# # Reworking the tail of the DLRM tower kernel: paired Gram products in every bank, the second-to-last tile's first-layer bias and Relu moved onto ScalarE, and its second layer moved earlier

A Trainium2 kernel in raw Bass, reviewed for correctness before it was run.

## The reference

~~~python
import numpy as np
import jax
import jax.numpy as jnp
def _softmax(x, axis=-1):
    return jax.nn.softmax(x, axis=axis)
def _gelu(x):
    return jax.nn.gelu(x, approximate=True)
def _silu(x):
    return jax.nn.silu(x)
def _sigmoid(x):
    return jax.nn.sigmoid(x)
def _layernorm(x, axis=-1, eps=1e-05):
    m = jnp.mean(x, axis=axis, keepdims=True)
    v = jnp.var(x, axis=axis, keepdims=True)
    return (x - m) / jnp.sqrt(v + eps)
def _scatter_add(tgt, idx, src, axis=0):
    return tgt.at[idx].add(src)
def _segment_sum(src, seg, n):
    return jax.ops.segment_sum(src, seg, n)
kernel_name = 'mk_dlrm_tower_d1_rec_r8_b9d384'
def setup_inputs(seed: int=0):
    np.random.seed(seed)
    _w = jnp.asarray
    def _rec_inputs():
        import jax
        import jax.numpy as jnp
        _tk = jax.random.key(seed)
        dense_ctx = jax.random.normal(jax.random.fold_in(_tk, 190), (2048, 16), jnp.float32)
        ids = jnp.stack([jax.random.randint(jax.random.fold_in(_tk, 200 + f), (2048,), 0, v, jnp.int32) for f, v in enumerate([1250, 12500, 1000, 1250, 1000, 1000, 1000, 1250, 1000, 1000, 1250, 1250, 12500, 12500, 1000, 12500, 12500, 1250, 1000, 12500, 1250, 12500, 12500, 1250, 1000, 1250, 1000, 1000, 1250, 1000, 1000, 1250])], axis=1)
        tbl_0 = 0.05 * jax.random.normal(jax.random.fold_in(_tk, 500 + 0), (1250, 256), jnp.float32)
        tbl_1 = 0.05 * jax.random.normal(jax.random.fold_in(_tk, 500 + 1), (12500, 256), jnp.float32)
        tbl_2 = 0.05 * jax.random.normal(jax.random.fold_in(_tk, 500 + 2), (1000, 256), jnp.float32)
        tbl_3 = 0.05 * jax.random.normal(jax.random.fold_in(_tk, 500 + 3), (1250, 256), jnp.float32)
        tbl_4 = 0.05 * jax.random.normal(jax.random.fold_in(_tk, 500 + 4), (1000, 256), jnp.float32)
        tbl_5 = 0.05 * jax.random.normal(jax.random.fold_in(_tk, 500 + 5), (1000, 256), jnp.float32)
        tbl_6 = 0.05 * jax.random.normal(jax.random.fold_in(_tk, 500 + 6), (1000, 256), jnp.float32)
        tbl_7 = 0.05 * jax.random.normal(jax.random.fold_in(_tk, 500 + 7), (1250, 256), jnp.float32)
        tbl_8 = 0.05 * jax.random.normal(jax.random.fold_in(_tk, 500 + 8), (1000, 256), jnp.float32)
        tbl_9 = 0.05 * jax.random.normal(jax.random.fold_in(_tk, 500 + 9), (1000, 256), jnp.float32)
        tbl_10 = 0.05 * jax.random.normal(jax.random.fold_in(_tk, 500 + 10), (1250, 256), jnp.float32)
        tbl_11 = 0.05 * jax.random.normal(jax.random.fold_in(_tk, 500 + 11), (1250, 256), jnp.float32)
        tbl_12 = 0.05 * jax.random.normal(jax.random.fold_in(_tk, 500 + 12), (12500, 256), jnp.float32)
        tbl_13 = 0.05 * jax.random.normal(jax.random.fold_in(_tk, 500 + 13), (12500, 256), jnp.float32)
        tbl_14 = 0.05 * jax.random.normal(jax.random.fold_in(_tk, 500 + 14), (1000, 256), jnp.float32)
        tbl_15 = 0.05 * jax.random.normal(jax.random.fold_in(_tk, 500 + 15), (12500, 256), jnp.float32)
        tbl_16 = 0.05 * jax.random.normal(jax.random.fold_in(_tk, 500 + 16), (12500, 256), jnp.float32)
        tbl_17 = 0.05 * jax.random.normal(jax.random.fold_in(_tk, 500 + 17), (1250, 256), jnp.float32)
        tbl_18 = 0.05 * jax.random.normal(jax.random.fold_in(_tk, 500 + 18), (1000, 256), jnp.float32)
        tbl_19 = 0.05 * jax.random.normal(jax.random.fold_in(_tk, 500 + 19), (12500, 256), jnp.float32)
        tbl_20 = 0.05 * jax.random.normal(jax.random.fold_in(_tk, 500 + 20), (1250, 256), jnp.float32)
        tbl_21 = 0.05 * jax.random.normal(jax.random.fold_in(_tk, 500 + 21), (12500, 256), jnp.float32)
        tbl_22 = 0.05 * jax.random.normal(jax.random.fold_in(_tk, 500 + 22), (12500, 256), jnp.float32)
        tbl_23 = 0.05 * jax.random.normal(jax.random.fold_in(_tk, 500 + 23), (1250, 256), jnp.float32)
        tbl_24 = 0.05 * jax.random.normal(jax.random.fold_in(_tk, 500 + 24), (1000, 256), jnp.float32)
        tbl_25 = 0.05 * jax.random.normal(jax.random.fold_in(_tk, 500 + 25), (1250, 256), jnp.float32)
        tbl_26 = 0.05 * jax.random.normal(jax.random.fold_in(_tk, 500 + 26), (1000, 256), jnp.float32)
        tbl_27 = 0.05 * jax.random.normal(jax.random.fold_in(_tk, 500 + 27), (1000, 256), jnp.float32)
        tbl_28 = 0.05 * jax.random.normal(jax.random.fold_in(_tk, 500 + 28), (1250, 256), jnp.float32)
        tbl_29 = 0.05 * jax.random.normal(jax.random.fold_in(_tk, 500 + 29), (1000, 256), jnp.float32)
        tbl_30 = 0.05 * jax.random.normal(jax.random.fold_in(_tk, 500 + 30), (1000, 256), jnp.float32)
        tbl_31 = 0.05 * jax.random.normal(jax.random.fold_in(_tk, 500 + 31), (1250, 256), jnp.float32)
        _rk = jax.random.fold_in(_tk, 7)
        W_top1 = 0.0441942 * jax.random.normal(jax.random.fold_in(_tk, 801), (512, 512), jnp.float32)
        W_top2 = 0.0441942 * jax.random.normal(jax.random.fold_in(_tk, 802), (512, 256), jnp.float32)
        W_top3 = 0.0625 * jax.random.normal(jax.random.fold_in(_tk, 803), (256, 1), jnp.float32)
        b_top1 = jnp.zeros((512,), jnp.float32)
        b_top2 = jnp.zeros((256,), jnp.float32)
        return (dense_ctx, ids, tbl_0, tbl_1, tbl_2, tbl_3, tbl_4, tbl_5, tbl_6, tbl_7, tbl_8, tbl_9, tbl_10, tbl_11, tbl_12, tbl_13, tbl_14, tbl_15, tbl_16, tbl_17, tbl_18, tbl_19, tbl_20, tbl_21, tbl_22, tbl_23, tbl_24, tbl_25, tbl_26, tbl_27, tbl_28, tbl_29, tbl_30, tbl_31, W_top1, b_top1, W_top2, b_top2, W_top3)
    dense_ctx, ids, tbl_0, tbl_1, tbl_2, tbl_3, tbl_4, tbl_5, tbl_6, tbl_7, tbl_8, tbl_9, tbl_10, tbl_11, tbl_12, tbl_13, tbl_14, tbl_15, tbl_16, tbl_17, tbl_18, tbl_19, tbl_20, tbl_21, tbl_22, tbl_23, tbl_24, tbl_25, tbl_26, tbl_27, tbl_28, tbl_29, tbl_30, tbl_31, W_top1, b_top1, W_top2, b_top2, W_top3 = _rec_inputs()
    def _L0_rec_setup():
        import jax, jax.numpy as jnp
        import numpy as np
        B, N, D = (1024, 32, 256)
        key = jax.random.key(seed)
        x = jax.random.normal(key, (B, N, D), dtype=jnp.float32)
        return {'x': x}
    _L0_rec_all = _L0_rec_setup()
    _L0_rec_in = {k: v for k, v in _L0_rec_all.items() if k in ()}
    del _L0_rec_all
    return {'dense_ctx': dense_ctx, 'ids': ids, 'tbl_0': tbl_0, 'tbl_1': tbl_1, 'tbl_2': tbl_2, 'tbl_3': tbl_3, 'tbl_4': tbl_4, 'tbl_5': tbl_5, 'tbl_6': tbl_6, 'tbl_7': tbl_7, 'tbl_8': tbl_8, 'tbl_9': tbl_9, 'tbl_10': tbl_10, 'tbl_11': tbl_11, 'tbl_12': tbl_12, 'tbl_13': tbl_13, 'tbl_14': tbl_14, 'tbl_15': tbl_15, 'tbl_16': tbl_16, 'tbl_17': tbl_17, 'tbl_18': tbl_18, 'tbl_19': tbl_19, 'tbl_20': tbl_20, 'tbl_21': tbl_21, 'tbl_22': tbl_22, 'tbl_23': tbl_23, 'tbl_24': tbl_24, 'tbl_25': tbl_25, 'tbl_26': tbl_26, 'tbl_27': tbl_27, 'tbl_28': tbl_28, 'tbl_29': tbl_29, 'tbl_30': tbl_30, 'tbl_31': tbl_31, 'W_top1': W_top1, 'b_top1': b_top1, 'W_top2': W_top2, 'b_top2': b_top2, 'W_top3': W_top3}
def reference(dense_ctx, ids, tbl_0, tbl_1, tbl_2, tbl_3, tbl_4, tbl_5, tbl_6, tbl_7, tbl_8, tbl_9, tbl_10, tbl_11, tbl_12, tbl_13, tbl_14, tbl_15, tbl_16, tbl_17, tbl_18, tbl_19, tbl_20, tbl_21, tbl_22, tbl_23, tbl_24, tbl_25, tbl_26, tbl_27, tbl_28, tbl_29, tbl_30, tbl_31, W_top1, b_top1, W_top2, b_top2, W_top3):
    import jax
    import jax.numpy as jnp
    def _L0_rec_ref(x):
        import jax, jax.numpy as jnp
        import numpy as np
        B, N, D = (1024, 32, 256)
        b, n, d = x.shape
        iu, ju = jnp.triu_indices(n, k=1)
        dots = jnp.einsum('bnd,bmd->bnm', x, x)
        return dots[:, iu, ju]
    e = jnp.stack([tbl_0[ids[:, 0]], tbl_1[ids[:, 1]], tbl_2[ids[:, 2]], tbl_3[ids[:, 3]], tbl_4[ids[:, 4]], tbl_5[ids[:, 5]], tbl_6[ids[:, 6]], tbl_7[ids[:, 7]], tbl_8[ids[:, 8]], tbl_9[ids[:, 9]], tbl_10[ids[:, 10]], tbl_11[ids[:, 11]], tbl_12[ids[:, 12]], tbl_13[ids[:, 13]], tbl_14[ids[:, 14]], tbl_15[ids[:, 15]], tbl_16[ids[:, 16]], tbl_17[ids[:, 17]], tbl_18[ids[:, 18]], tbl_19[ids[:, 19]], tbl_20[ids[:, 20]], tbl_21[ids[:, 21]], tbl_22[ids[:, 22]], tbl_23[ids[:, 23]], tbl_24[ids[:, 24]], tbl_25[ids[:, 25]], tbl_26[ids[:, 26]], tbl_27[ids[:, 27]], tbl_28[ids[:, 28]], tbl_29[ids[:, 29]], tbl_30[ids[:, 30]], tbl_31[ids[:, 31]]], axis=1)
    z = _L0_rec_ref(e)
    z = z.reshape(z.shape[0], -1)
    h = jnp.concatenate([z, dense_ctx], axis=1)
    h = jnp.maximum(h @ W_top1 + b_top1, 0.0)
    h = jnp.maximum(h @ W_top2 + b_top2, 0.0)
    y = h @ W_top3
    return y
_drawn_inputs = setup_inputs
def setup_inputs(seed=0):
    import zlib
    import numpy as np
    out = dict(_drawn_inputs(seed))
    spreads = {'b_top1': (0.0, 0.1), 'b_top2': (0.0, 0.1)}
    factors = {}
    for name, (base, spread) in spreads.items():
        noise = np.random.default_rng([zlib.crc32(name.encode()), seed]).standard_normal(out[name].shape)
        drawn = base * np.exp(spread * noise) if base else spread * noise
        out[name] = jnp.asarray(drawn.astype(out[name].dtype))
    for name, factor in factors.items():
        out[name] = (out[name] * factor).astype(out[name].dtype)
    return out
~~~

## The kernel before

This version passed the check below.

~~~python
from contextlib import ExitStack
import numpy as np
import concourse.bass as bass
import concourse.mybir as mybir
FIELDS = 32
D = 256
P = 128
BATCH = 2048
CONTEXT = 16
HALF = FIELDS // 2
PAIRS = FIELDS * (FIELDS - 1) // 2
CYCLIC = FIELDS * (HALF - 1)
HIDDEN1 = 512
HIDDEN2 = 256
SMALL_ROWS = 1000
EVEN_FIELDS = [2, 4, 5]
ODD_FIELDS = [6, 8, 9]
SMALL_FIELDS = EVEN_FIELDS + ODD_FIELDS
SMALL = len(SMALL_FIELDS)
SLOTS = SMALL_FIELDS + [f for f in range(FIELDS) if f not in SMALL_FIELDS]
TILES = BATCH // P
def pair_order():
    upper = np.zeros((FIELDS, FIELDS), np.int64)
    rows, cols = np.triu_indices(FIELDS, k=1)
    upper[rows, cols] = upper[cols, rows] = np.arange(PAIRS)
    upper = upper[np.ix_(SLOTS, SLOTS)]
    order = [upper[i, (i + k) % FIELDS] for i in range(FIELDS) for k in range(1, HALF)]
    order += [upper[i, i + HALF] for i in range(HALF)]
    order += list(range(PAIRS, PAIRS + CONTEXT))
    return np.array(order)
def dlrm_tower(nc, dense_ctx, ids, small_ids, tables, w1, b1, w2, b2, w3, out):
    fp32 = mybir.dt.float32
    fp32r = mybir.dt.float32r
    int32 = mybir.dt.int32
    ALU = mybir.AluOpType
    ACT = mybir.ActivationFunctionType
    CHUNKS = D // P
    QUADS = P // FIELDS
    GROUPS = P // QUADS
    FEATURES = PAIRS + CONTEXT
    COLS = FIELDS - 1
    KC = FEATURES // P
    M1 = HIDDEN1 // P
    ZROW = FIELDS + HALF
    SUB = 8
    SP = SMALL_ROWS // SUB
    SP_WIDE = SP // 16 * 16
    EVENS = len(EVEN_FIELDS)
    PAIRED = [list(range(f, min(f + 2, FIELDS))) for f in range(SMALL, FIELDS, 2)]
    ODD_PAIRED = [list(range(f, min(f + 2, SMALL))) for f in range(EVENS, SMALL, 2)]
    UNITS = [(0, unit) for unit in PAIRED + ODD_PAIRED]
    BEGIN = [0, len(UNITS)]
    for later in range(1, TILES):
        UNITS += [(later, unit) for unit in PAIRED]
        BEGIN.append(len(UNITS))
    PLACES = 9
    ACT_UNITS = [0, 2, 4, 6, 8, 10, 12]
    RING = 4
    LOOK_AFTER = [2, 5, 8, 11]
    SPLIT_AFTER = [0, 2, 5, 8]
    EARLY_AFTER = [3, 4, 5, 6]
    FIRST_EARLY_AFTER = [0, 1, 2, 3]
    TURN_FEATURES_AFTER = 6
    PLACE_AFTER = 7
    LATE_LAYER1_AFTER = 11
    LAST_FEATURES_AFTER = 2
    PARTS = 8
    GPP = GROUPS // PARTS
    BANK_GROUPS = GROUPS // 2
    HALVES = 2
    WIDE = 2 * COLS
    LAST_BANKS = 4
    LAST_GROUPS = GROUPS // LAST_BANKS
    AT_ONCE = 2
    STEPS = SUB // AT_ONCE
    IDS_RING = 3
    OUTS = 4 * CHUNKS
    LOOKUPS, FIRST = [], {}
    for step in range(-1, TILES):
        FIRST[step] = len(LOOKUPS)
        n = step + 1
        if step == -1:
            LOOKUPS += [(f, 0, 2) for f in range(EVENS)] + [(EVENS, 1, 2)]
        elif n < TILES and n % 2 == 0:
            LOOKUPS += [(f, n, 2) for f in range(EVENS)]
        elif n < TILES:
            LOOKUPS += [(f, n, min(2, TILES - n)) for f in range(EVENS + (n == 1), SMALL)]
    FIRST[TILES] = len(LOOKUPS)
    PRODUCTS = CHUNKS * SUB * 2
    ctx = ExitStack()
    with ctx:
        def sbuf(name, shape, dt=fp32):
            return ctx.enter_context(nc.sbuf_tensor(name, shape, dt))
        def psum(name, shape):
            return ctx.enter_context(nc.psum_tensor(name, shape, fp32))
        def sem(name):
            return ctx.enter_context(nc.semaphore(name))
        row_ids = sbuf("row_ids", [P, TILES, FIELDS], int32)
        ids_across = sbuf("ids_across", [P, IDS_RING, 2 * P], int32)
        row_numbers = sbuf("row_numbers", [SP, SUB], int32)
        sub_row = sbuf("sub_row", [SP, SUB])
        one_hot = [sbuf(f"one_hot{i}", [SP, SUB, 2 * P], fp32r) for i in range(2)]
        with nc.sbuf_tensor("landed", [SP, SMALL, SUB, 2, D], fp32) as landed:
            pass
        small = sbuf("small", [SP, SMALL, SUB, 2, D], fp32r)
        rows = sbuf("rows", [P, PLACES, 2, D])
        turned = sbuf("turned", [P, CHUNKS, P, FIELDS])
        ahead = sbuf("ahead", [P, SMALL, CHUNKS, 2 * P])
        products = sbuf("products", [P, COLS * (ZROW + 1)])
        area = sbuf("area", [P, SUB * D])
        w1_sb = sbuf("w1_sb", [P, KC, HIDDEN1])
        w2_sb = sbuf("w2_sb", [P, M1, HIDDEN2])
        w3_sb = sbuf("w3_sb", [P, HIDDEN2])
        b1_sb = sbuf("b1_sb", [P, M1])
        b2_sb = sbuf("b2_sb", [P, HIDDEN2])
        ident = sbuf("ident", [P, P])
        y_sb = sbuf("y_sb", [P, TILES])
        quad_ps = psum("quad_ps", [P, LAST_BANKS, 512])
        gram_ps = quad_ps[:, 0:2, :]
        turn_ps = [psum(f"turn_ps{i}", [P, 512]) for i in range(RING - 2)] + [quad_ps[:, b, :] for b in (2, 3)]
        look_ps = psum("look_ps", [P, 512])
        top_ps = psum("top_ps", [P, KC * P])
        features = area[:, 0:FEATURES]
        features_t = area[:, FEATURES:2 * FEATURES].rearrange("p (k s) -> p k s", k=KC)
        hidden1 = area[:, 2 * FEATURES:3 * FEATURES].rearrange("p (m s) -> p m s", m=M1)
        last_h1 = [top_ps, turn_ps[0], turn_ps[2], turn_ps[3]]
        last_h2 = look_ps
        late_h1 = look_ps
        late_h2 = turn_ps[1]
        weighted = area[:, 3 * FEATURES:3 * FEATURES + HIDDEN2]
        y_rows = area[0:TILES, 0:P]
        high_ps = [bank[0:SP, 0:AT_ONCE * D].rearrange("p (r d) -> p r d", r=AT_ONCE)
                   for bank in (gram_ps[:, 1, :], top_ps)]
        square = products[:, 0:COLS * ZROW].rearrange("p (i j) -> p i j", j=ZROW)
        last_features_t = products[:, 0:FEATURES].rearrange("p (k s) -> p k s", k=KC)
        last_hidden1 = products[:, FEATURES:2 * FEATURES].rearrange("p (m s) -> p m s", m=M1)
        diagonal = products[:, :].rearrange("p (i k) -> p i k", k=ZROW + 1)
        row_ids_in = [sem(f"row_ids_in{i}") for i in range(2)]
        ids_across_in = [sem(f"ids_across_in{i}") for i in range(IDS_RING)]
        dense_in = sem("dense_in")
        weights_in = sem("weights_in")
        table_in = [sem(f"table_in{i}") for i in range(SMALL)]
        gathered = [sem(f"gathered{i}") for i in range(PLACES)]
        row_numbers_ready = sem("row_numbers_ready")
        ident_zero = sem("ident_zero")
        ident_ready = sem("ident_ready")
        sub_row_ready = sem("sub_row_ready")
        high_copied = sem("high_copied")
        low_parts = sem("low_parts")
        high_ready = sem("high_ready")
        one_hot_made = sem("one_hot_made")
        looked_up = sem("looked_up")
        look_kept = sem("look_kept")
        act_placed = sem("act_placed")
        dve_placed = sem("dve_placed")
        turn_done = sem("turn_done")
        act_kept = sem("act_kept")
        dve_kept = sem("dve_kept")
        gram_done = sem("gram_done")
        last_gram_done = sem("last_gram_done")
        act_aligned = sem("act_aligned")
        dve_aligned = sem("dve_aligned")
        unfolded = sem("unfolded")
        last_wrapped = sem("last_wrapped")
        dve_picked = sem("dve_picked")
        wrapped = sem("wrapped")
        picked = sem("picked")
        ft_done = sem("ft_done")
        ft_kept = sem("ft_kept")
        h1_done = sem("h1_done")
        last_h1_done = sem("last_h1_done")
        h1_kept = sem("h1_kept")
        late_h1_kept = sem("late_h1_kept")
        h2_done = sem("h2_done")
        h2_kept = sem("h2_kept")
        y_done = sem("y_done")
        y_turned = sem("y_turned")
        y_kept = sem("y_kept")
        y_out = sem("y_out")
        PICKS = 3
        LOADED = KC + 4
        def by_act(n):
            return n - BEGIN[UNITS[n][0]] in ACT_UNITS
        def n_act_kept(n):
            return sum(by_act(m) for m in range(n + 1))
        def n_dve_kept(n):
            return sum(not by_act(m) for m in range(n + 1))
        def n_gathered(n):
            return 16 * sum(len(UNITS[m][1]) for m in range(n % PLACES, n + 1, PLACES))
        def n_ids(n):
            return 16 * (n // IDS_RING + 1)
        block = ctx.enter_context(nc.Block())
        @block.sync
        def _(sp):
            def load_ids(n):
                f, t, tiles = LOOKUPS[n]
                if n >= IDS_RING:
                    sp.wait_ge(one_hot_made, n - IDS_RING + 1)
                sp.dma_start(ids_across[:, n % IDS_RING, 0:tiles * P],
                             small_ids[f, t * P:(t + tiles) * P].partition_broadcast(P),
                             ).then_inc(ids_across_in[n % IDS_RING], 16)
            def load_table(i):
                table = tables[i].rearrange("(p r) d -> p r d", r=SUB)
                sp.dma_start(landed[0:SP_WIDE, i, :, 1, :], table[0:SP_WIDE, :, :]).then_inc(table_in[i], 16)
                sp.dma_start(landed[SP_WIDE:SP, i, :, 1, :], table[SP_WIDE:SP, :, :]).then_inc(table_in[i], 16)
            def load_dense(t):
                if t > 0:
                    sp.wait_ge(ft_done, t)
                sp.dma_start(features[:, PAIRS:FEATURES], dense_ctx[t * P:(t + 1) * P, :]).then_inc(dense_in, 16)
            sp.dma_start(row_ids[:, 0, :], ids[:, 0, :]).then_inc(row_ids_in[0], 16)
            load_ids(0)
            load_table(0)
            load_ids(1)
            load_ids(2)
            load_table(1)
            sp.dma_start(row_ids[:, 1:TILES, :], ids[:, 1:TILES, :]).then_inc(row_ids_in[1], 16)
            load_ids(3)
            load_ids(4)
            for i in range(2, SMALL):
                load_table(i)
            load_dense(0)
            sp.dma_start(w2_sb[:, :, :], w2.rearrange("(k p) n -> p k n", p=P)).then_inc(weights_in, 16)
            sp.dma_start(w3_sb[:, :], w3.rearrange("n a -> (a n)").partition_broadcast(P)).then_inc(weights_in, 16)
            sp.dma_start(b1_sb[:, :], b1).then_inc(weights_in, 16)
            sp.dma_start(b2_sb[:, :], b2.partition_broadcast(P)).then_inc(weights_in, 16)
            for c in range(KC):
                sp.dma_start(w1_sb[:, c, :], w1[c * P:(c + 1) * P, :]).then_inc(weights_in, 16)
            load_ids(5)
            for t in range(TILES):
                if t + 2 in FIRST:
                    for n in range(FIRST[t + 1], FIRST[t + 2]):
                        load_ids(n)
                if t + 1 < TILES:
                    load_dense(t + 1)
            sp.wait_ge(y_kept, 1)
            sp.dma_start(out.rearrange("(t p) a -> t (p a)", p=P), y_rows).then_inc(y_out, 16)
            sp.wait_ge(y_out, 16)
        @block.gpsimd
        def _(pool):
            def gather(n):
                t, unit = UNITS[n]
                if n == 0 or n == BEGIN[1]:
                    pool.wait_ge(row_ids_in[t], 16)
                if n >= PLACES:
                    pool.wait_ge(turn_done, n - PLACES + 1)
                for j, f in enumerate(unit):
                    pool.indirect_dma_start(
                        out=rows[:, n % PLACES, j, :], out_offset=None, in_=tables[f],
                        in_offset=bass.IndirectOffsetOnAxis(ap=row_ids[:, t, f:f + 1], axis=0),
                    ).then_inc(gathered[n % PLACES], 16)
            pool.memset(ident[:, :], 0.0).then_inc(ident_zero, 1)
            pool.wait_ge(ident_zero, 1)
            pool.affine_select(out=ident[:, :], in_=ident[:, :], compare_op=ALU.not_equal, fill=1.0,
                               base=0, pattern=[[-1, P]], channel_multiplier=1).then_inc(ident_ready, 1)
            pool.iota(row_numbers[:, :], pattern=[[1, SUB]], base=0,
                      channel_multiplier=SUB).then_inc(row_numbers_ready, 1)
            for n in range(len(UNITS)):
                gather(n)
        @block.tensor
        def _(pe):
            def turn(n):
                _, unit = UNITS[n]
                pe.wait_ge(gathered[n % PLACES], n_gathered(n))
                if n >= RING:
                    if by_act(n - RING):
                        pe.wait_ge(act_kept, n_act_kept(n - RING))
                    else:
                        pe.wait_ge(dve_kept, n_dve_kept(n - RING))
                for c in range(CHUNKS):
                    for j in range(len(unit)):
                        at = (c * len(unit) + j) * P
                        last = pe.transpose(turn_ps[n % RING][:, at:at + P],
                                            rows[:, n % PLACES, j, c * P:(c + 1) * P], ident[:, :])
                last.then_inc(turn_done, 1)
            def look_up(n, first, end):
                f, _, tiles = LOOKUPS[n]
                width = tiles * P
                if first == 0:
                    pe.wait_ge(one_hot_made, n + 1)
                    if n < SMALL:
                        pe.wait_ge(low_parts, (f + 1) * STEPS)
                    if n > 0:
                        pe.wait_ge(look_kept, n)
                for k in range(first, end):
                    c, r, part = k // (2 * SUB), k // 2 % SUB, k % 2
                    last = pe.matmul(look_ps[:, c * width:(c + 1) * width],
                                     small[:, f, r, part, c * P:(c + 1) * P], one_hot[n % 2][:, r, 0:width],
                                     start=(r == 0 and part == 0), stop=(r == SUB - 1 and part == 1))
                if end == PRODUCTS:
                    last.then_inc(looked_up, 1)
            def gram(t, portion):
                if portion == 0:
                    pe.wait_ge(act_kept, n_act_kept(BEGIN[t + 1] - 1))
                    pe.wait_ge(dve_kept, n_dve_kept(BEGIN[t + 1] - 1))
                    pe.wait_ge(act_placed, t + 1)
                    if t > 0:
                        pe.wait_ge(dve_placed, t)
                    if t > 0:
                        pe.wait_ge(unfolded, t)
                if t == 0 and portion == PARTS // 2:
                    pe.wait_ge(low_parts, SMALL * STEPS)
                for g in range(portion * GPP, (portion + 1) * GPP):
                    at = g % BANK_GROUPS * COLS
                    for c in range(CHUNKS):
                        for q in range(QUADS):
                            s = q * FIELDS + g
                            last = pe.matmul(gram_ps[q * FIELDS:(q + 1) * FIELDS, g // BANK_GROUPS, at:at + COLS],
                                             turned[:, c, s, :], turned[:, c, s, 0:COLS],
                                             start=(c == 0), stop=(c == CHUNKS - 1))
                if portion == PARTS - 1:
                    last.then_inc(gram_done, 1)
            def last_gram(portion):
                t = TILES - 1
                if portion == 0:
                    pe.wait_ge(act_kept, n_act_kept(BEGIN[t + 1] - 1))
                    pe.wait_ge(dve_kept, n_dve_kept(BEGIN[t + 1] - 1))
                    pe.wait_ge(act_placed, t + 1)
                    if t > 0:
                        pe.wait_ge(dve_placed, t)
                    pe.wait_ge(unfolded, t)
                for g in range(portion * GPP, (portion + 1) * GPP):
                    at = g % LAST_GROUPS * WIDE
                    for c in range(CHUNKS):
                        if g // LAST_GROUPS == LAST_BANKS - 1:
                            for q in range(QUADS):
                                s = QUADS * g + q
                                last = pe.matmul(quad_ps[q * FIELDS:(q + 1) * FIELDS, g // LAST_GROUPS, at:at + COLS],
                                                 turned[:, c, s, :], turned[:, c, s, 0:COLS],
                                                 start=(c == 0), stop=(c == CHUNKS - 1))
                            continue
                        for h in range(HALVES):
                            s = QUADS * g + 2 * h
                            pair = turned[:, c, s:s + 2, :]
                            last = pe.matmul(quad_ps[h * 2 * FIELDS:(h + 1) * 2 * FIELDS, g // LAST_GROUPS, at:at + WIDE],
                                             pair.rearrange("d s f -> d (s f)"), pair[:, :, 0:COLS], start=(c == 0), stop=(c == CHUNKS - 1))
                if (portion + 1) * GPP % LAST_GROUPS == 0:
                    last.then_inc(last_gram_done, 1)
            def turn_features(t):
                pe.wait_ge(picked, t * PICKS + 1)
                if t == TILES - 1:
                    pe.wait_ge(dve_picked, 1)
                if t == TILES - 1:
                    pe.wait_ge(y_done, t - 1)
                    pe.wait_ge(ft_kept, t)
                elif t > 0:
                    pe.wait_ge(y_done, t)
                for c in range(KC):
                    if c == KC - 1:
                        if t < TILES - 1:
                            pe.wait_ge(picked, (t + 1) * PICKS)
                        else:
                            pe.wait_ge(picked, t * PICKS + 2)
                            pe.wait_ge(dve_picked, 2)
                        pe.wait_ge(dense_in, (t + 1) * 16)
                    last = pe.transpose(top_ps[:, c * P:(c + 1) * P], features[:, c * P:(c + 1) * P], ident[:, :])
                last.then_inc(ft_done, 1)
            def layer1(t, m):
                if m == 0:
                    pe.wait_ge(ft_kept, t + 1)
                    if t == 0:
                        pe.wait_ge(weights_in, 16 * LOADED)
                    if t == TILES - 2:
                        pe.wait_ge(look_kept, len(LOOKUPS))
                bank = last_h1[m] if t == TILES - 1 else late_h1 if t == TILES - 2 else top_ps
                turned_features = last_features_t if t == TILES - 1 else features_t
                for c in range(KC):
                    last = pe.matmul(bank[:, m * P:(m + 1) * P], w1_sb[:, c, m * P:(m + 1) * P],
                                     turned_features[:, c, :], start=(c == 0), stop=(c == KC - 1))
                if t == TILES - 1:
                    last.then_inc(last_h1_done, 1)
                elif m == M1 - 1:
                    last.then_inc(h1_done, 1)
            def layer2(t):
                bank, hidden = top_ps, hidden1
                if t < TILES - 2:
                    pe.wait_ge(h1_kept, (t + 1) * M1)
                elif t == TILES - 2:
                    pe.wait_ge(late_h1_kept, M1)
                    bank = late_h2
                else:
                    bank, hidden = last_h2, last_hidden1
                for c in range(M1):
                    if t == TILES - 1:
                        pe.wait_ge(h1_kept, (t - 1) * M1 + c + 1)
                    last = pe.matmul(bank[:, 0:HIDDEN2], hidden[:, c, :],
                                     w2_sb[:, c, :], start=(c == 0), stop=(c == M1 - 1))
                last.then_inc(h2_done, 1)
            def turn_all(t):
                for i in range(len(EARLY_AFTER), BEGIN[t + 1] - BEGIN[t]):
                    turn(BEGIN[t] + i)
                    if i == TURN_FEATURES_AFTER:
                        turn_features(t - 1)
                    if t == TILES - 1 and i == LATE_LAYER1_AFTER:
                        layer1(t - 1, 0)
                if t < TILES - 1:
                    for m in range(M1):
                        layer1(t - 1, m)
            def look_between(t, k):
                made = FIRST[t + 1] - FIRST[t]
                for n in range(made):
                    begin, end = (n * (PARTS + 1) + made - 1) // made, ((n + 1) * (PARTS + 1) + made - 1) // made
                    if begin <= k < end:
                        look_up(FIRST[t] + n, PRODUCTS * (k - begin) // (end - begin),
                                PRODUCTS * (k + 1 - begin) // (end - begin))
            pe.wait_ge(ident_ready, 1)
            for i in range(BEGIN[1]):
                turn(i)
                if i in LOOK_AFTER:
                    look_up(LOOK_AFTER.index(i), 0, PRODUCTS)
            for t in range(TILES):
                if t > 0:
                    turn_all(t)
                for k in range(PARTS):
                    look_between(t, k)
                    if t < TILES - 1:
                        gram(t, k)
                    else:
                        last_gram(k)
                    if 0 < t < TILES - 1 and k == 0:
                        layer2(t - 1)
                    early_after = EARLY_AFTER if t > 0 else FIRST_EARLY_AFTER
                    if k in early_after and t + 1 < TILES:
                        turn(BEGIN[t + 1] + early_after.index(k))
                look_between(t, PARTS)
            for m in range(1, M1):
                layer1(TILES - 2, m)
                if m == LAST_FEATURES_AFTER:
                    turn_features(TILES - 1)
            for m in range(M1):
                layer1(TILES - 1, m)
            layer2(TILES - 2)
            layer2(TILES - 1)
            pe.wait_ge(y_done, TILES)
            pe.transpose(top_ps[0:TILES, 0:P], y_sb[:, :], ident[:, :]).then_inc(y_turned, 1)
        @block.scalar
        def _(act):
            def keep_turned(n):
                t, unit = UNITS[n]
                act.wait_ge(turn_done, n + 1)
                if t > 0:
                    act.wait_ge(gram_done, t)
                f = unit[0]
                act.activation(turned[:, :, :, f:f + len(unit)],
                               turn_ps[n % RING][:, 0:CHUNKS * len(unit) * P].rearrange(
                                   "p (c f s) -> p c s f", c=CHUNKS, f=len(unit)), ACT.Copy).then_inc(act_kept, 1)
            def keep_looked_up(n):
                f, _, tiles = LOOKUPS[n]
                act.wait_ge(looked_up, n + 1)
                if n >= FIRST[1]:
                    act.wait_ge(dve_placed, LOOKUPS[n][1] - 1)
                act.activation(ahead[:, f, :, 0:tiles * P],
                               look_ps[:, 0:CHUNKS * tiles * P].rearrange("p (c s) -> p c s", c=CHUNKS),
                               ACT.Copy).then_inc(look_kept, 1)
            def place(t):
                act.wait_ge(look_kept, FIRST[t] if t > 0 else EVENS)
                if t > 0:
                    act.wait_ge(gram_done, t)
                fs, half = (slice(EVENS, SMALL), 1 - t % 2) if t > 0 else (slice(0, EVENS), 0)
                act.activation(turned[:, :, :, fs].rearrange("p c s f -> p f c s"),
                               ahead[:, fs, :, half * P:(half + 1) * P], ACT.Copy).then_inc(act_placed, 1)
            def pick(t):
                act.wait_ge(unfolded, t + 1)
                act.activation(square[:, FIELDS - HALF + 1:COLS, FIELDS:ZROW],
                               square[:, FIELDS - HALF + 1:COLS, 0:HALF], ACT.Copy).then_inc(wrapped, 1)
                act.wait_ge(wrapped, t + 1)
                if t > 0:
                    act.wait_ge(ft_done, t)
                cyclic = features[:, 0:CYCLIC].rearrange("p (i k) -> p i k", i=FIELDS)
                act.activation(cyclic[:, 0:COLS, :], diagonal[:, 0:COLS, 1:HALF], ACT.Copy).then_inc(picked, 1)
                act.activation(cyclic[:, COLS, :], square[:, 0:HALF - 1, COLS], ACT.Copy).then_inc(picked, 1)
                act.activation(features[:, CYCLIC:PAIRS], diagonal[:, 0:HALF, HALF], ACT.Copy).then_inc(picked, 1)
            def align(b):
                act.wait_ge(last_gram_done, b + 1)
                both = quad_ps[:, b, 0:LAST_GROUPS * WIDE].rearrange("p (g h j) -> p h g j", h=2, j=COLS)
                for q in (1, 3):
                    at = slice(q * FIELDS, (q + 1) * FIELDS)
                    act.activation(both[at, 0, :, :], both[at, 1, :, :], ACT.Copy).then_inc(act_aligned, 1)
            def last_pick():
                act.wait_ge(unfolded, TILES)
                act.wait_ge(ft_done, TILES - 1)
                cyclic = features[:, 0:CYCLIC].rearrange("p (i k) -> p i k", i=FIELDS)
                act.activation(cyclic[:, 0:FIELDS - HALF + 1, :], diagonal[:, 0:FIELDS - HALF + 1, 1:HALF],
                               ACT.Copy).then_inc(picked, 1)
                act.activation(features[:, CYCLIC:PAIRS], diagonal[:, 0:HALF, HALF], ACT.Copy).then_inc(picked, 1)
            def keep_features(t):
                act.wait_ge(ft_done, t + 1)
                if 0 < t < TILES - 1:
                    act.wait_ge(h1_done, t)
                act.activation(last_features_t if t == TILES - 1 else features_t, top_ps[:, :].rearrange("p (k s) -> p k s", k=KC),
                               ACT.Copy).then_inc(ft_kept, 1)
            def keep_hidden1(t):
                if t < TILES - 1:
                    act.wait_ge(h1_done, t + 1)
                if t == 0:
                    act.wait_ge(weights_in, 16 * LOADED)
                elif t < TILES - 1:
                    act.wait_ge(h2_done, t)
                hidden = last_hidden1 if t == TILES - 1 else hidden1
                for m in range(M1):
                    if t == TILES - 1:
                        act.wait_ge(last_h1_done, m + 1)
                    bank = last_h1[m] if t == TILES - 1 else top_ps
                    act.activation(hidden[:, m, :], bank[:, m * P:(m + 1) * P], ACT.Relu,
                                   bias=b1_sb[:, m:m + 1]).then_inc(h1_kept, 1)
            def split_high(i):
                act.wait_ge(table_in[i], 32)
                act.activation(small[:, i, :, 0, :], landed[:, i, :, 1, :], ACT.Copy).then_inc(high_ready, 1)
                act.wait_ge(high_ready, i + 1)
                for k in range(STEPS):
                    n = i * STEPS + k
                    if n >= 2:
                        act.wait_ge(low_parts, n - 1)
                    act.activation(high_ps[n % 2], small[:, i, k * AT_ONCE:(k + 1) * AT_ONCE, 0, :],
                                   ACT.Copy).then_inc(high_copied, 1)
            for i in range(BEGIN[1]):
                if i in ACT_UNITS:
                    keep_turned(i)
                if i in SPLIT_AFTER:
                    split_high(SPLIT_AFTER.index(i))
                if i in LOOK_AFTER[:EVENS]:
                    keep_looked_up(LOOK_AFTER.index(i))
                if i == LOOK_AFTER[EVENS]:
                    place(0)
            keep_looked_up(EVENS)
            for i in range(len(SPLIT_AFTER), SMALL):
                split_high(i)
            for t in range(TILES):
                if t > 0:
                    keep_turned(BEGIN[t] + ACT_UNITS[0])
                    keep_turned(BEGIN[t] + ACT_UNITS[1])
                    if FIRST[t] > FIRST[t - 1]:
                        keep_looked_up(FIRST[t] - 1)
                    pick(t - 1)
                    keep_turned(BEGIN[t] + ACT_UNITS[2])
                    keep_turned(BEGIN[t] + ACT_UNITS[3])
                    keep_features(t - 1)
                    keep_turned(BEGIN[t] + ACT_UNITS[4])
                    place(t)
                    keep_turned(BEGIN[t] + ACT_UNITS[5])
                    keep_turned(BEGIN[t] + ACT_UNITS[6])
                    if t < TILES - 1:
                        keep_hidden1(t - 1)
                for n in range(FIRST[t], FIRST[t + 1] - 1):
                    keep_looked_up(n)
            align(0)
            align(2)
            last_pick()
            keep_features(TILES - 1)
            keep_hidden1(TILES - 1)
            act.wait_ge(y_turned, 1)
            act.activation(y_rows, top_ps[0:TILES, 0:P], ACT.Copy).then_inc(y_kept, 1)
        @block.vector
        def _(dve):
            def keep_turned(n):
                t, unit = UNITS[n]
                dve.wait_ge(turn_done, n + 1)
                if t > 0:
                    dve.wait_ge(gram_done, t)
                f = unit[0]
                dve.tensor_copy(turned[:, :, :, f:f + len(unit)],
                                turn_ps[n % RING][:, 0:CHUNKS * len(unit) * P].rearrange(
                                    "p (c f s) -> p c s f", c=CHUNKS, f=len(unit))).then_inc(dve_kept, 1)
            def place_evens(t):
                dve.wait_ge(look_kept, FIRST[t])
                dve.wait_ge(gram_done, t)
                dve.tensor_copy(turned[:, :, :, 0:EVENS].rearrange("p c s f -> p f c s"),
                                ahead[:, 0:EVENS, :, t % 2 * P:(t % 2 + 1) * P]).then_inc(dve_placed, 1)
            def unfold(t):
                dve.wait_ge(gram_done, t + 1)
                if t > 0:
                    dve.wait_ge(picked, t * PICKS)
                grams = gram_ps[:, :, 0:BANK_GROUPS * COLS].rearrange("p b (g j) -> p j b g", j=COLS)
                dve.transpose(square[:, 0:COLS, 0:FIELDS], grams).then_inc(unfolded, 1)
            def align(b):
                dve.wait_ge(last_gram_done, b + 1)
                both = quad_ps[:, b, 0:LAST_GROUPS * WIDE].rearrange("p (g h j) -> p h g j", h=2, j=COLS)
                for q in (1, 3):
                    at = slice(q * FIELDS, (q + 1) * FIELDS)
                    dve.tensor_copy(both[at, 0, :, :], both[at, 1, :, :]).then_inc(dve_aligned, 1)
            def last_unfold():
                dve.wait_ge(picked, (TILES - 1) * PICKS)
                dve.wait_ge(act_aligned, 4)
                dve.wait_ge(dve_aligned, 2)
                dve.wait_ge(last_gram_done, LAST_BANKS)
                grams = quad_ps[:, :, 0:LAST_GROUPS * WIDE].rearrange("p b (g h j) -> p h j b g", h=2, j=COLS)
                dve.transpose(square[:, 0:COLS, 0:FIELDS], grams[:, 0, :, :, :]).then_inc(unfolded, 1)
            def last_pick():
                dve.wait_ge(unfolded, TILES)
                dve.tensor_copy(square[:, FIELDS - HALF + 1:COLS, FIELDS:ZROW],
                                square[:, FIELDS - HALF + 1:COLS, 0:HALF]).then_inc(last_wrapped, 1)
                dve.wait_ge(last_wrapped, 1)
                dve.wait_ge(ft_done, TILES - 1)
                cyclic = features[:, 0:CYCLIC].rearrange("p (i k) -> p i k", i=FIELDS)
                dve.tensor_copy(cyclic[:, FIELDS - HALF + 1:COLS, :],
                                diagonal[:, FIELDS - HALF + 1:COLS, 1:HALF]).then_inc(dve_picked, 1)
                dve.tensor_copy(cyclic[:, COLS, :], square[:, 0:HALF - 1, COLS]).then_inc(dve_picked, 1)
            def keep_late_hidden1():
                dve.wait_ge(h1_done, TILES - 1)
                dve.wait_ge(h2_done, TILES - 2)
                for m in range(M1):
                    dve.tensor_scalar(hidden1[:, m, :], late_h1[:, m * P:(m + 1) * P], b1_sb[:, m:m + 1], 0.0,
                                      ALU.add, ALU.max).then_inc(late_h1_kept, 1)
            def last_layers(t):
                dve.wait_ge(h2_done, t + 1)
                if t == 0:
                    dve.wait_ge(weights_in, 16 * LOADED)
                else:
                    dve.wait_ge(y_done, t)
                bank = last_h2 if t == TILES - 1 else late_h2 if t == TILES - 2 else top_ps
                biased = bank[:, HIDDEN2:2 * HIDDEN2]
                dve.tensor_tensor(biased, bank[:, 0:HIDDEN2], b2_sb[:, :], ALU.add).then_inc(h2_kept, 1)
                dve.wait_ge(h2_kept, t + 1)
                dve.scalar_tensor_tensor(out=weighted, in0=biased, scalar=0.0, in1=w3_sb[:, :],
                                         op0=ALU.max, op1=ALU.mult, accum_out=y_sb[:, t:t + 1]).then_inc(y_done, 1)
            def split_low(i):
                for k in range(STEPS):
                    n, part = i * STEPS + k, slice(k * AT_ONCE, (k + 1) * AT_ONCE)
                    dve.wait_ge(high_copied, n + 1)
                    dve.tensor_tensor(small[:, i, part, 1, :], landed[:, i, part, 1, :], high_ps[n % 2],
                                             ALU.subtract).then_inc(low_parts, 1)
            def make_one_hot(n):
                _, _, tiles = LOOKUPS[n]
                width = tiles * P
                dve.wait_ge(ids_across_in[n % IDS_RING], n_ids(n))
                if n >= 2:
                    dve.wait_ge(looked_up, n - 1)
                for r in range(SUB):
                    last = dve.tensor_scalar(one_hot[n % 2][:, r, 0:width], ids_across[0:SP, n % IDS_RING, 0:width],
                                             sub_row[:, r:r + 1], None, ALU.is_equal)
                last.then_inc(one_hot_made, 1)
            dve.wait_ge(row_numbers_ready, 1)
            dve.tensor_copy(sub_row[:, :], row_numbers[:, :]).then_inc(sub_row_ready, 1)
            dve.wait_ge(sub_row_ready, 1)
            make_one_hot(0)
            make_one_hot(1)
            for i in range(BEGIN[1]):
                if i not in ACT_UNITS:
                    keep_turned(i)
                if i in SPLIT_AFTER:
                    split_low(SPLIT_AFTER.index(i))
                if i in LOOK_AFTER[:2]:
                    make_one_hot(LOOK_AFTER.index(i) + 2)
            make_one_hot(EVENS + 1)
            for i in range(len(SPLIT_AFTER), SMALL):
                split_low(i)
            for t in range(TILES):
                if t > 0:
                    unfold(t - 1)
                    for n in range(BEGIN[t], BEGIN[t + 1]):
                        if not by_act(n):
                            keep_turned(n)
                        if n - BEGIN[t] == PLACE_AFTER:
                            place_evens(t)
                for k, n in enumerate(range(FIRST[t] + 1, FIRST[t + 1] + 1)):
                    if n < len(LOOKUPS):
                        make_one_hot(n)
                    if k == 0 and t > 0:
                        last_layers(t - 1)
            align(1)
            last_unfold()
            last_pick()
            keep_late_hidden1()
            last_layers(TILES - 2)
            last_layers(TILES - 1)
def kernel(**inputs):
    import concourse.bacc as bacc
    from concourse.bass_utils import run_bass_kernel_spmd
    nc = bacc.Bacc("TRN2", target_bir_lowering=False, num_devices=1)
    laid = {name: np.ascontiguousarray(a) for name, a in inputs.items()}
    laid["W_top1"] = np.ascontiguousarray(laid["W_top1"][pair_order()])
    by_slot = laid["ids"][:, SLOTS]
    by_slot[-P:] = by_slot[-P:].reshape(P // FIELDS, FIELDS, -1).transpose(1, 0, 2).reshape(P, -1)
    laid["small_ids"] = np.ascontiguousarray(by_slot[:, :SMALL].T)
    laid["ids"] = np.ascontiguousarray(by_slot.reshape(TILES, P, FIELDS).transpose(1, 0, 2))
    laid["b_top1"] = np.ascontiguousarray(laid["b_top1"].reshape(-1, P).T)
    arrays, aps = {}, {}
    for name, a in laid.items():
        arrays[f"in_{name}"] = a
        aps[name] = nc.dram_tensor(f"in_{name}", a.shape, mybir.dt.from_np(a.dtype), kind="ExternalInput").ap()
    out = nc.dram_tensor("out_y", (BATCH, 1), mybir.dt.float32, kind="ExternalOutput").ap()
    dlrm_tower(nc, aps["dense_ctx"], aps["ids"], aps["small_ids"], [aps[f"tbl_{f}"] for f in SLOTS],
               aps["W_top1"], aps["b_top1"], aps["W_top2"], aps["b_top2"], aps["W_top3"], out)
    r = run_bass_kernel_spmd(nc, [arrays], core_ids=[0])
    return r.results[0]["out_y"]
~~~

## The change

The change shortens the tail after the last tile's Gram products. The fourth bank now uses the same two-sample matmuls as the other three, and its alignment copies are shared between ScalarE and VectorE. The bias and Relu of tile 14's first layer move from one VectorE loop to four ScalarE steps, each released by its own `late_h1_done` increment and placed in gaps of ScalarE's work. The tile's second layer then runs before the last tile's first layer instead of after it.

~~~diff
--- before.py
+++ after.py
@@ -62,9 +62,8 @@
     FIRST_EARLY_AFTER = [0, 1, 2, 3]
     TURN_FEATURES_AFTER = 6
     PLACE_AFTER = 7
     LATE_LAYER1_AFTER = 11
-    LAST_FEATURES_AFTER = 2
     PARTS = 8
     GPP = GROUPS // PARTS
     BANK_GROUPS = GROUPS // 2
     HALVES = 2
@@ -168,8 +167,9 @@
         ft_done = sem("ft_done")
         ft_kept = sem("ft_kept")
         h1_done = sem("h1_done")
         last_h1_done = sem("last_h1_done")
+        late_h1_done = sem("late_h1_done")
         h1_kept = sem("h1_kept")
         late_h1_kept = sem("late_h1_kept")
         h2_done = sem("h2_done")
         h2_kept = sem("h2_kept")
@@ -320,15 +320,8 @@
                     pe.wait_ge(unfolded, t)
                 for g in range(portion * GPP, (portion + 1) * GPP):
                     at = g % LAST_GROUPS * WIDE
                     for c in range(CHUNKS):
-                        if g // LAST_GROUPS == LAST_BANKS - 1:
-                            for q in range(QUADS):
-                                s = QUADS * g + q
-                                last = pe.matmul(quad_ps[q * FIELDS:(q + 1) * FIELDS, g // LAST_GROUPS, at:at + COLS],
-                                                 turned[:, c, s, :], turned[:, c, s, 0:COLS],
-                                                 start=(c == 0), stop=(c == CHUNKS - 1))
-                            continue
                         for h in range(HALVES):
                             s = QUADS * g + 2 * h
                             pair = turned[:, c, s:s + 2, :]
                             last = pe.matmul(quad_ps[h * 2 * FIELDS:(h + 1) * 2 * FIELDS, g // LAST_GROUPS, at:at + WIDE],
@@ -367,8 +360,10 @@
                     last = pe.matmul(bank[:, m * P:(m + 1) * P], w1_sb[:, c, m * P:(m + 1) * P],
                                      turned_features[:, c, :], start=(c == 0), stop=(c == KC - 1))
                 if t == TILES - 1:
                     last.then_inc(last_h1_done, 1)
+                elif t == TILES - 2:
+                    last.then_inc(late_h1_done, 1)
                 elif m == M1 - 1:
                     last.then_inc(h1_done, 1)
             def layer2(t):
                 bank, hidden = top_ps, hidden1
@@ -423,13 +418,12 @@
                         turn(BEGIN[t + 1] + early_after.index(k))
                 look_between(t, PARTS)
             for m in range(1, M1):
                 layer1(TILES - 2, m)
-                if m == LAST_FEATURES_AFTER:
-                    turn_features(TILES - 1)
+            turn_features(TILES - 1)
+            layer2(TILES - 2)
             for m in range(M1):
                 layer1(TILES - 1, m)
-            layer2(TILES - 2)
             layer2(TILES - 1)
             pe.wait_ge(y_done, TILES)
             pe.transpose(top_ps[0:TILES, 0:P], y_sb[:, :], ident[:, :]).then_inc(y_turned, 1)
         @block.scalar
@@ -468,12 +462,12 @@
                 cyclic = features[:, 0:CYCLIC].rearrange("p (i k) -> p i k", i=FIELDS)
                 act.activation(cyclic[:, 0:COLS, :], diagonal[:, 0:COLS, 1:HALF], ACT.Copy).then_inc(picked, 1)
                 act.activation(cyclic[:, COLS, :], square[:, 0:HALF - 1, COLS], ACT.Copy).then_inc(picked, 1)
                 act.activation(features[:, CYCLIC:PAIRS], diagonal[:, 0:HALF, HALF], ACT.Copy).then_inc(picked, 1)
-            def align(b):
+            def align(b, quarters=(1, 3)):
                 act.wait_ge(last_gram_done, b + 1)
                 both = quad_ps[:, b, 0:LAST_GROUPS * WIDE].rearrange("p (g h j) -> p h g j", h=2, j=COLS)
-                for q in (1, 3):
+                for q in quarters:
                     at = slice(q * FIELDS, (q + 1) * FIELDS)
                     act.activation(both[at, 0, :, :], both[at, 1, :, :], ACT.Copy).then_inc(act_aligned, 1)
             def last_pick():
                 act.wait_ge(unfolded, TILES)
@@ -501,8 +495,13 @@
                         act.wait_ge(last_h1_done, m + 1)
                     bank = last_h1[m] if t == TILES - 1 else top_ps
                     act.activation(hidden[:, m, :], bank[:, m * P:(m + 1) * P], ACT.Relu,
                                    bias=b1_sb[:, m:m + 1]).then_inc(h1_kept, 1)
+            def keep_late_hidden1(m):
+                act.wait_ge(late_h1_done, m + 1)
+                act.wait_ge(h2_done, TILES - 2)
+                act.activation(hidden1[:, m, :], late_h1[:, m * P:(m + 1) * P], ACT.Relu,
+                               bias=b1_sb[:, m:m + 1]).then_inc(late_h1_kept, 1)
             def split_high(i):
                 act.wait_ge(table_in[i], 32)
                 act.activation(small[:, i, :, 0, :], landed[:, i, :, 1, :], ACT.Copy).then_inc(high_ready, 1)
                 act.wait_ge(high_ready, i + 1)
@@ -542,10 +541,15 @@
                         keep_hidden1(t - 1)
                 for n in range(FIRST[t], FIRST[t + 1] - 1):
                     keep_looked_up(n)
             align(0)
+            keep_late_hidden1(0)
             align(2)
+            align(3, (3,))
+            keep_late_hidden1(1)
+            keep_late_hidden1(2)
             last_pick()
+            keep_late_hidden1(3)
             keep_features(TILES - 1)
             keep_hidden1(TILES - 1)
             act.wait_ge(y_turned, 1)
             act.activation(y_rows, top_ps[0:TILES, 0:P], ACT.Copy).then_inc(y_kept, 1)
@@ -570,19 +574,18 @@
                 if t > 0:
                     dve.wait_ge(picked, t * PICKS)
                 grams = gram_ps[:, :, 0:BANK_GROUPS * COLS].rearrange("p b (g j) -> p j b g", j=COLS)
                 dve.transpose(square[:, 0:COLS, 0:FIELDS], grams).then_inc(unfolded, 1)
-            def align(b):
+            def align(b, quarters=(1, 3)):
                 dve.wait_ge(last_gram_done, b + 1)
                 both = quad_ps[:, b, 0:LAST_GROUPS * WIDE].rearrange("p (g h j) -> p h g j", h=2, j=COLS)
-                for q in (1, 3):
+                for q in quarters:
                     at = slice(q * FIELDS, (q + 1) * FIELDS)
                     dve.tensor_copy(both[at, 0, :, :], both[at, 1, :, :]).then_inc(dve_aligned, 1)
             def last_unfold():
                 dve.wait_ge(picked, (TILES - 1) * PICKS)
-                dve.wait_ge(act_aligned, 4)
-                dve.wait_ge(dve_aligned, 2)
-                dve.wait_ge(last_gram_done, LAST_BANKS)
+                dve.wait_ge(act_aligned, 5)
+                dve.wait_ge(dve_aligned, 3)
                 grams = quad_ps[:, :, 0:LAST_GROUPS * WIDE].rearrange("p b (g h j) -> p h j b g", h=2, j=COLS)
                 dve.transpose(square[:, 0:COLS, 0:FIELDS], grams[:, 0, :, :, :]).then_inc(unfolded, 1)
             def last_pick():
                 dve.wait_ge(unfolded, TILES)
@@ -593,14 +596,8 @@
                 cyclic = features[:, 0:CYCLIC].rearrange("p (i k) -> p i k", i=FIELDS)
                 dve.tensor_copy(cyclic[:, FIELDS - HALF + 1:COLS, :],
                                 diagonal[:, FIELDS - HALF + 1:COLS, 1:HALF]).then_inc(dve_picked, 1)
                 dve.tensor_copy(cyclic[:, COLS, :], square[:, 0:HALF - 1, COLS]).then_inc(dve_picked, 1)
-            def keep_late_hidden1():
-                dve.wait_ge(h1_done, TILES - 1)
-                dve.wait_ge(h2_done, TILES - 2)
-                for m in range(M1):
-                    dve.tensor_scalar(hidden1[:, m, :], late_h1[:, m * P:(m + 1) * P], b1_sb[:, m:m + 1], 0.0,
-                                      ALU.add, ALU.max).then_inc(late_h1_kept, 1)
             def last_layers(t):
                 dve.wait_ge(h2_done, t + 1)
                 if t == 0:
                     dve.wait_ge(weights_in, 16 * LOADED)
@@ -656,11 +653,11 @@
                         make_one_hot(n)
                     if k == 0 and t > 0:
                         last_layers(t - 1)
             align(1)
+            align(3, (1,))
             last_unfold()
             last_pick()
-            keep_late_hidden1()
             last_layers(TILES - 2)
             last_layers(TILES - 1)
 def kernel(**inputs):
     import concourse.bacc as bacc
~~~

## The check

The check is the build for the chip, then a run in the instruction-level simulator with its race detector on. The run must end, and the outputs must be finite and agree with the reference within bounds. The ways it can end:

A. it passes
B. a data race: two accesses to the same memory (SBUF, PSUM or DRAM) that nothing orders, a PSUM bank conflict among them
C. a semaphore race: a wait that different increments can meet, or an increment or clear that is not ordered with a wait and can change what the wait sees
D. deadlock or hang: instructions wait on each other for ever, whether the build finds the cycle, the simulator stops, or the run times out
E. NaN or inf turns up in an output or on the way
F. wrong values: finite, but they differ from the reference by more than the check allows
G. a read of memory that was never written or still holds another tile's data, or an access out of bounds
H. the build refuses the kernel: no space, an operand or instruction that the hardware rules do not allow, or a check of the builder such as low-precision accumulation
I. the chip stops the program with an error

## The review, before the run

**Least trusted place: `late_h1`, which is the single bank `look_ps`.** PE writes it in `layer1(14, m)`, at columns `m * P:(m + 1) * P`. ScalarE reads it in the new `keep_late_hidden1(m)`.

The old VectorE version waited `h1_done >= TILES - 1`, so all four column blocks were finished before any read. The new wait is `act.wait_ge(late_h1_done, m + 1)`, which covers only blocks 0 to m. PE waits for nothing from ScalarE between blocks 1, 2 and 3: `for m in range(1, M1): layer1(TILES - 2, m)` runs straight through.

- m = 0: `layer1(14, 0)` runs inside `turn_all(15)`. The read follows `align(0)`, probably while PE is still on later Gram portions. No semaphore orders it before `layer1(14, 1)`.
- m = 1: ScalarE finishes `align(3, (3,))` after `last_gram_done` reaches 4. That copies 8 × 31 = 248 elements, about 0.35 µs. PE meanwhile starts block 1: four fp32 matmuls of 128 columns, taking longer than that. When `late_h1_done` reaches 2, ScalarE reads columns 128:256 as PE writes columns 256:384 of the same bank, on all 128 partitions.
- m = 2: the read can likewise meet block 3.
- m = 3: no later tile-14 block follows. `layer2(14)` waits for all four `late_h1_kept` before `layer2(15)` reuses the bank.

The bytes are disjoint, but the bank and quadrants are the same. The Trainium skill's page "PSUM — Partial Sum Buffer" says such a PE write against a ScalarE read collides even at disjoint columns, and that PSUM must be guarded by bank × quadrant. The rest of the kernel follows this: `last_h1 = [top_ps, turn_ps[0], turn_ps[2], turn_ps[3]]` gives each block that is drained early its own bank.

**Bank 3 alignment.** ScalarE copies partitions 96–127 and VectorE copies 32–63, both released by `last_gram_done >= 4`. They share the bank at the same time, in different quadrants, which the same page allows. A detector working by whole bank would object here too.

**Counts.**
- `act_aligned`: 2 + 2 + 1 = 5. `dve_aligned`: 2 + 1 = 3. Both match `last_unfold`.
- The removed `last_gram_done` wait is covered by VectorE's own `align(3, (1,))`.
- `h1_done` now ends at 14. Its largest remaining waits are 14, in `keep_features(14)` and `keep_hidden1(13)`.
- `late_h1_done` reaches 4 and `late_h1_kept` reaches 4.
- `h1_kept` is 56 before the last tile, and `layer2(15)` waits 57 to 60.
- `h2_done >= 14` comes from `layer2(13)`, issued during tile 14's Gram, so `hidden1` is free to overwrite.

**Deadlock.** PE runs `turn_features(15)`, `layer2(14)`, `layer1(15)`. ScalarE runs `last_pick`, `keep_late_hidden1(3)`, `keep_features(15)`. Each wait is met by work placed earlier on the other engine. VectorE's `last_layers(14)` needs `h2_done >= 15`, which now comes sooner.

**Other buffers, found safe.**
- `late_h2` is `turn_ps[1]`, whose last turned data was drained before the Gram began.
- `top_ps` is guarded by `ft_kept >= 15` and `y_done >= 14`.
- Quad banks 2 and 3 are reused by `layer1(15)` after `dve_picked`, hence after the unfold.
- `last_features_t` overwrites `products` only after `ft_done >= 16`, which follows every pick.

**Layout and numerics.** Bank 3 holds 8 × 62 = 496 columns, within 512. Quadrants 0 and 2 have valid data at h = 0; quadrants 1 and 3 at h = 1, which the copies move. Relu with a per-partition bias equals the old add and max. A later `start` in the bank clears bits, not finished sums. No unwritten bytes are read.

Chances: A 0.14, B 0.80, C 0.01, D 0.01, E 0.005, F 0.015, G 0.01, H 0.005, I 0.005.

Forecast: B.

## The result

The version failed with a data race.

~~~text
PsumBankConflict: PSUM bank conflict (core 0): PE WRITE(look_ps) and the earlier Activation READ(look_ps) both use PSUM bank 6, partitions 0-31, and nothing orders them: the earlier instruction is Activation instruction #340 and engine PE is only synchronized with Activation instructions through #337. Two engines may not access one 2048-byte PSUM bank within the same 32-partition quadrant at the same time, reads included and whether or not their bytes overlap (here partitions 0-127 on Activation and 0-127 on PE): the bank is one single-ported RAM per partition and the hardware does not arbitrate. On trn2 the NEFF runs to completion and NRT reports TRAINIUM_NC_ERROR_TYPE_PSUM_COLLISION (NRT_EXEC_COMPLETED_WITH_ERR, code 1004), a colliding read can return corrupted data and a colliding Activation or DVE write is mostly dropped; measured for every pairing of a PE write, an Activation read or write and a DVE read or write in one block, clean across quadrants and across banks. Order the two with a semaphore wait, or put them on different banks. (neuron-cc's scheduler fences such pairs, in a pass concourse does not run; Tile serializes the accesses to each PSUM bank.)
Prior Instruction I-9916 : ACT Activation wait:S[h2_done]>=14 out=[dt.float32@area_set+1024:[[2048, 128], [1, 128]]] in=[dt.float32@look_ps_set:[[512, 128], [1, 128]], dt.float32@b1_sb_set:[[4, 128], [1, 1]], 1, 0] func=ActivationFunctionType.Relu  update:S[late_h1_kept]++1
Current Instruction I-9044 :  PE Matmult out=[dt.float32@look_ps_set+128:[[512, 128], [1, 128]]] in=[dt.float32@area_set+512:[[2048, 128], [1, 128]], dt.float32@w1_sb_set+128:[[2048, 128], [1, 128]]] start_tensor_calc=True stop_tensor_calc=False tile_size=(128, 128) tile_position=(0, 0) 
~~~

## The repair

A later version passed the same check. Against the failing version:

~~~diff
--- before.py
+++ after.py
@@ -124,7 +124,7 @@
         hidden1 = area[:, 2 * FEATURES:3 * FEATURES].rearrange("p (m s) -> p m s", m=M1)
         last_h1 = [top_ps, turn_ps[0], turn_ps[2], turn_ps[3]]
         last_h2 = look_ps
-        late_h1 = look_ps
+        late_h1 = [look_ps, turn_ps[0], turn_ps[1], look_ps]
         late_h2 = turn_ps[1]
         weighted = area[:, 3 * FEATURES:3 * FEATURES + HIDDEN2]
         y_rows = area[0:TILES, 0:P]
@@ -354,7 +354,9 @@
                         pe.wait_ge(weights_in, 16 * LOADED)
                     if t == TILES - 2:
                         pe.wait_ge(look_kept, len(LOOKUPS))
-                bank = last_h1[m] if t == TILES - 1 else late_h1 if t == TILES - 2 else top_ps
+                bank = last_h1[m] if t == TILES - 1 else late_h1[m] if t == TILES - 2 else top_ps
+                if t == TILES - 2 and m == M1 - 1:
+                    pe.wait_ge(late_h1_kept, 1)
                 turned_features = last_features_t if t == TILES - 1 else features_t
                 for c in range(KC):
                     last = pe.matmul(bank[:, m * P:(m + 1) * P], w1_sb[:, c, m * P:(m + 1) * P],
@@ -499,7 +501,7 @@
             def keep_late_hidden1(m):
                 act.wait_ge(late_h1_done, m + 1)
                 act.wait_ge(h2_done, TILES - 2)
-                act.activation(hidden1[:, m, :], late_h1[:, m * P:(m + 1) * P], ACT.Relu,
+                act.activation(hidden1[:, m, :], late_h1[m][:, m * P:(m + 1) * P], ACT.Relu,
                                bias=b1_sb[:, m:m + 1]).then_inc(late_h1_kept, 1)
             def split_high(i):
                 act.wait_ge(table_in[i], 32)
~~~

## Which parts matter

Each of these was run through the same check:

- only the part of the repair at lines 357 to 357 (from `bank = last_h1[m] if t == TILES - 1 else late_h1 if t == TILES - 2 els`) of the failing version: was refused by the build ("IndexError: too many indices for AP: access pattern is 1-dimensional, but 2 were indexed /   line 259, in dlrm_tower: @block.tensor /   line 409, in _: turn_all(t)")
- only the part of the repair at lines 502 to 502 (from `act.activation(hidden1[:, m, :], late_h1[:, m * P:(m + 1) * P], ACT.Re`) of the failing version: was refused by the build ("IndexError: too many indices for AP: access pattern is 1-dimensional, but 2 were indexed /   line 678, in kernel: dlrm_tower(nc, aps["dense_ctx"], aps["ids"], aps["small_ids"], [aps[f"tbl_{f}"] for f in SLOTS], /   line 429, in dlrm_tower: @block.scalar")
- the repair without its part at lines 127 to 127 (from `late_h1 = look_ps`) of the failing version: was refused by the build ("IndexError: too many indices for AP: access pattern is 1-dimensional, but 2 were indexed /   line 259, in dlrm_tower: @block.tensor /   line 409, in _: turn_all(t)")

## Why

The fault is one PSUM bank shared by a producer and a consumer that now work block by block. In the failing version `late_h1 = look_ps` holds all four 128-column blocks of tile 14's first layer. The old VectorE code waited for `h1_done`, which came only after the fourth block. The change lets ScalarE start on block m as soon as `act.wait_ge(late_h1_done, m + 1)` passes, while nothing makes PE wait for that read before it writes the next block.

The two instructions in the message can be identified. The PE matmul writes `look_ps_set+128` with `w1_sb_set+128` and `area_set+512`. That is `layer1(TILES - 2, 1)` with c = 0, since `features_t` begins at column 512 of `area`. The Activation reads `look_ps_set` from column 0 and writes `area_set+1024`, which is `hidden1[:, 0, :]`, so it is `keep_late_hidden1(0)`.

The instruction numbers fit as well. PE's last wait on ScalarE before block 1 is at the head of `last_gram(0)`, for all of tile 15's `act_kept` and `act_placed`. The last ScalarE instruction this covers is the tile's final `keep_turned`, unit 12. No lookups remain after it. `align(0)` then issues two copies and `keep_late_hidden1(0)` follows, three instructions later: 337 to 340.

The columns are disjoint, 0–127 against 128–255, but the bank and all four quadrants are the same. The same gap leaves read 0 unordered with writes 2 and 3, read 1 with writes 2 and 3, and read 2 with write 3. The run printed only the first pair.

The repair spreads the blocks over banks with `late_h1 = [look_ps, turn_ps[0], turn_ps[1], look_ps]`, and both users index the list with `late_h1[m]`. This puts blocks 0, 1 and 2 in three different banks. Block 3 returns to block 0's bank, so PE gains `pe.wait_ge(late_h1_kept, 1)`, which orders read 0 before that write. This is real separation and real ordering, not a silenced check.

The borrowed banks are free at that point:

- Units 208 and 209 are the last turned units in `turn_ps[0]` and `turn_ps[1]`, and `last_gram(0)` has already waited for both to be kept.
- `layer2(TILES - 2)` waits for `late_h1_kept` to reach 4 before it writes `turn_ps[1]`. `layer1(TILES - 1, 1)`, which writes `turn_ps[0]`, comes after it in PE order.
- Block 0 stays in `look_ps` because it runs inside `turn_all`, while the ring is still in use.

The new wait cannot hang. It stands before block 3 in PE order. The holder, `keep_late_hidden1(0)`, needs block 0, the first `last_gram_done` and `h2_done` at 14, all issued earlier by PE.

The partial runs do not rank the lines. Each was refused with an IndexError, because `late_h1[m]` was applied to the plain bank `look_ps`; they show only that the two uses need the list. No run separates the wait from the new banks. From the code, dropping the wait would leave read 0 against write 3 in `look_ps` (not run). Keeping one bank and waiting for `late_h1_kept >= m` before each block m > 0 should also order everything, at the price of stalling PE (not run).

The bank 3 matmuls, the split alignment and the `layer2` move stayed in the version that passed, so they are not the fault.

## On a chip

Harm is possible on a chip: the Trainium skill's page "PSUM — Partial Sum Buffer" reports that a PE write meeting a ScalarE read in one bank and quadrant raises `PSUM_COLLISION` (status 1004), mostly with wrong data in the read, even at disjoint columns. Whether the accesses really overlap depends on timing, and no chip run is shown.

## The review in hindsight

The forecast was right. The deciding step was comparing the new `act.wait_ge(late_h1_done, m + 1)` with the old wait for the whole bank, and then finding that nothing makes PE wait for ScalarE's read of a block before it writes the next one.

There is a flaw of emphasis. The review gave its worked numbers to the read of block 1 against the write of block 2. For block 0 it said only that the read "probably" runs during later Gram portions, with no semaphore ordering it. That block 0 read against block 1's write is the pair the tool reported, because the detector judges by synchronization and not by likely timing.

The claim that four fp32 matmuls take longer than ScalarE's copy was not supported by any figure shown, and the argument did not need it.

The remark that a whole-bank detector would also object to the shared bank 3 alignment is answered by the tool text, which tests per 32-partition quadrant. The repaired version kept that alignment and passed.

## What to carry to other kernels

When a wait on a whole PSUM result is split into waits on its pieces, list which bank each piece occupies and check that the producer's next write to that bank waits for the consumer. Disjoint columns do not help: two engines must be ordered per bank and 32-partition quadrant. Either give each early-drained piece its own free bank and check that bank's earlier and later users as well, or have the producer wait on the consumer's semaphore before it returns to the bank. An access that probably finishes in time is still unordered.
